# A change to a kernel

A Trainium2 kernel in Tile. Each change is traced through the code before it is run; then its result is given, and at the end why.

## The inputs

From the reference program:

~~~python
kernel_name = 'mk_gnn_preln_d1_gnn_r8_1a4c0d'
_drawn_inputs = setup_inputs
def setup_inputs(seed: int=0):
    np.random.seed(seed)
    _w = jnp.asarray
    def _rec_inputs():
        import jax
        import jax.numpy as jnp
        _gk = jax.random.key(seed)
        x = -0.0005121 + 1.001 * jax.random.normal(jax.random.fold_in(_gk, 1), (6250, 64), jnp.float32)
        _s = jax.random.randint(jax.random.fold_in(_gk, 2), (100000,), 0, 6250, jnp.int32)
        _d = jax.random.randint(jax.random.fold_in(_gk, 3), (100000,), 0, 6250, jnp.int32)
        _loop = jnp.arange(6250, dtype=jnp.int32)
        src = jnp.concatenate([_s, _d, _loop])
        dst = jnp.concatenate([_d, _s, _loop])
        _o = jnp.argsort(dst, stable=True)
        src = src[_o]
        dst = dst[_o]
        edge_attr_64 = -8.16379e-05 + 0.999858 * jax.random.normal(jax.random.fold_in(_gk, 12), (206250, 64), jnp.float32)
        return (x, src, dst, edge_attr_64)
    x, src, dst, edge_attr_64 = _rec_inputs()
    def _L0_gnn_setup():
        import jax, jax.numpy as jnp
        import numpy as np
        N_NODES = 6250
        N_EDGES = 200000
        HID = 64
        key = jax.random.key(seed)
        ks = jax.random.split(key, 8)
        node_feat = jax.random.normal(ks[0], (N_NODES, HID), dtype=jnp.float32)
        edge_feat = jax.random.normal(ks[1], (N_EDGES, HID), dtype=jnp.float32)
        src = jax.random.randint(ks[2], (N_EDGES,), 0, N_NODES, dtype=jnp.int32)
        dst = jax.random.randint(ks[3], (N_EDGES,), 0, N_NODES, dtype=jnp.int32)
        s1 = 1.0 / np.sqrt(HID)
        s2 = 1.0 / np.sqrt(2 * HID)
        W1 = jax.random.uniform(ks[4], (HID, 2 * HID), jnp.float32, -s1, s1)
        b1 = jax.random.uniform(ks[5], (2 * HID,), jnp.float32, -s1, s1)
        W2 = jax.random.uniform(ks[6], (2 * HID, HID), jnp.float32, -s2, s2)
        b2 = jax.random.uniform(ks[7], (HID,), jnp.float32, -s2, s2)
        return {'node_feat': node_feat, 'edge_feat': edge_feat, 'src': src, 'dst': dst, 'W1': W1, 'b1': b1, 'W2': W2, 'b2': b2}
    _L0_gnn_all = _L0_gnn_setup()
    _L0_gnn_in = {k: v for k, v in _L0_gnn_all.items() if k in ('W1', 'b1', 'W2', 'b2')}
    del _L0_gnn_all
    return {'x': x, 'src': src, 'dst': dst, 'edge_attr_64': edge_attr_64, 'L0_gnn_W1': _L0_gnn_in['W1'], 'L0_gnn_b1': _L0_gnn_in['b1'], 'L0_gnn_W2': _L0_gnn_in['W2'], 'L0_gnn_b2': _L0_gnn_in['b2']}
def setup_inputs(seed=0):
    import zlib
    import numpy as np
    out = dict(_drawn_inputs(seed))
    spreads = {}
    factors = {'L0_gnn_b1': 7.07, 'L0_gnn_b2': 3.761}
    for name, (base, spread) in spreads.items():
        noise = np.random.default_rng([zlib.crc32(name.encode()), seed]).standard_normal(out[name].shape)
        drawn = base * np.exp(spread * noise) if base else spread * noise
        out[name] = jnp.asarray(drawn.astype(out[name].dtype))
    for name, factor in factors.items():
        out[name] = (out[name] * factor).astype(out[name].dtype)
    return out
~~~

## The kernel

This version passes the check below. Parts that the changes do not touch are left out, as marked.

~~~python
from contextlib import ExitStack
import concourse.bass as bass
import concourse.tile as tile
from concourse import mybir
from concourse.bass import ds
from concourse.masks import make_identity
from concourse._compat import with_exitstack
F32 = mybir.dt.float32
BF16 = mybir.dt.bfloat16
I32 = mybir.dt.int32
I16 = mybir.dt.int16
AF = mybir.ActivationFunctionType
OP = mybir.AluOpType
AX = mybir.AxisListType
PSUM = bass.MemoryType.PSUM
P = 128
N = 6250
E = 206250
D = 64
# ... lines 20 to 22 left out
J = 8
G = -(-E // (P * J))
GN = 256
GB = 2
W = 42
CN = 42
JQ = 4
JP = 3
CT = JQ * JP
CE = CT * P
CQ = JP * P
QS = (0, 8, 19, 21)
WQ = 21
QP = 32
assert WQ <= QP and JQ * QP == 128 and QS[-1] + WQ == CN
# ... lines 38 to 44 stand in the diff
LO_BITS = 7
# ... lines 46 to 60 stand in the diff
FAR = 16383
ST = 6
STEPS = BT // ST
# ... lines 64 to 70 stand in the diff
NR = GN * P * J // L1 // P
# ... lines 72 to 87 stand in the diff
    dram = ctx.enter_context(tc.tile_pool(name="dram", bufs=1, space=bass.MemoryType.DRAM))
    ps = ctx.enter_context(tc.tile_pool(name="ps", bufs=2, space=PSUM))
    work = ctx.enter_context(tc.tile_pool(name="work", bufs=2))
    small = ctx.enter_context(tc.tile_pool(name="small", bufs=1))
    table = dram.tile([HI * P, D], F32, name="table")
    packed = dram.tile([QA * 2 * P * J, 1], I32, name="packed")
# ... lines 94 to 100 stand in the diff
    order = tc.manual_schedule()
    order.__enter__()
    firsts_i = small.tile([P, NR], I32, name="firsts_i")
    nc.sync.dma_start(firsts_i.unsqueeze(2), dst_g.rearrange("q h (r k) -> q (h r) k", k=L1)[:, :, 0:1])
    src = pr.tile([P, GA * J], I32, name="src")
    nc.scalar.dma_start(src, src_t[:, :GA * J])
    dstn = pr.tile([P, 2, P * J], I32, name="dstn")
    nc.sync.dma_start(dstn, dst_g)
    firstp_i = small.tile([1, GP], I32, name="firstp_i")
    nc.scalar.dma_start(firstp_i.rearrange("o (q h k) -> o q h k", h=2, k=1),
                        dst_g[GA // 2:G // 2, :, 0:1].unsqueeze(0))
    xl = consts.tile([P, HI + 1, D], F32, tag="x", name="xl")
    nc.sync.dma_start(xl[:, :HI - 1, :], x[:N - N % P, :].rearrange("(h l) d -> l h d", l=P))
    nc.gpsimd.memset(xl[:, HI - 1, :], 0.0)
    nc.sync.dma_start(xl[:N % P, HI - 1, :], x[N - N % P:, :])
# ... lines 116 to 132 left out
    nc.gpsimd.iota(iota_hw, pattern=[[HW, IC + 1]], base=0, channel_multiplier=0,
                   allow_small_or_imprecise_dtypes=True)
    iota_v = pr.tile([P, P], F32, name="iota_v")
    nc.gpsimd.iota(iota_v, pattern=[[V, P]], base=-HW, channel_multiplier=0,
                   allow_small_or_imprecise_dtypes=True)
    nfirst = small.tile([P, IC], F32, name="nfirst")
    nc.gpsimd.iota(nfirst, pattern=[[HW, IC]], base=0, channel_multiplier=V,
                   allow_small_or_imprecise_dtypes=True)
    ident = consts.tile([P, P], F32, name="ident")
    make_identity(nc, ident)
    iota = consts.tile([P, WR], F32, name="iota")
    nc.gpsimd.iota(iota, pattern=[[1, WR]], base=0, channel_multiplier=0,
                   allow_small_or_imprecise_dtypes=True)
    iota_lo = consts.tile([P, P], BF16, name="iota_lo")
    nc.gpsimd.iota(iota_lo, pattern=[[1, P]], base=0, channel_multiplier=0,
                   allow_small_or_imprecise_dtypes=True)
# ... lines 149 to 153 left out
    for k, of in enumerate((1.0 - W, 0.5, WQ - 0.5, SPAN - 0.5)):
        nc.gpsimd.memset(edge_w[:, k:k + 1], of)
    needed = small.tile([1, GP], F32, name="needed")
    nc.gpsimd.iota(needed, pattern=[[31, GP]], base=NEED_P, channel_multiplier=0,
                   allow_small_or_imprecise_dtypes=True)
    begins_i = pr.tile([P, NC], I32, name="begins_i")
    nc.gpsimd.iota(begins_i, pattern=[[CV, NC]], base=P, channel_multiplier=-1)
    row_e = small.tile([1, JQ], F32, name="row_e")
    nc.gpsimd.iota(row_e, pattern=[[CQ, JQ]], base=0, channel_multiplier=0, allow_small_or_imprecise_dtypes=True)
# ... lines 163 to 167 left out
    nc.gpsimd.iota(iota_q, pattern=[[CN, CQ]], base=CN - 1, channel_multiplier=0)
    select = consts.tile([P, W], F32, name="select")
    nc.gpsimd.memset(select, 1.0)
    for q in range(JQ):
        part = select[q * QP:(q + 1) * QP, :]
        nc.gpsimd.affine_select(part, part, pattern=[[1, W]], compare_op=OP.is_equal, fill=0.0, base=-QS[q],
                                channel_multiplier=-1)
        nc.gpsimd.affine_select(part, part, pattern=[[0, W]], compare_op=OP.is_ge, fill=0.0, base=WQ - 1,
                                channel_multiplier=-1)
# ... lines 177 to 193 left out
    nc.vector.tensor_tensor(less, rest.unsqueeze(2).to_broadcast([P, NR, P]),
                            iota_v.unsqueeze(1).to_broadcast([P, NR, P]), op=OP.is_lt)
    pf = ps.tile([P, IC], F32, tag="po", name="pf", bufs=1)
# ... lines 197 to 200 left out
    nc.vector.tensor_scalar(row, pf, float(P * NR - 1), 0.0, op0=OP.add, op1=OP.max)
    row_i = small.tile([P, IC], I32, name="row_i")
    nc.vector.tensor_copy(row_i, row)
    middle = small.tile([P, IC], F32, name="middle")
    nc.vector.tensor_scalar(middle, row, float(L1), float(L1 // 2), op0=OP.mult, op1=OP.add)
    nhalf = small.tile([P, IC], F32, name="nhalf")
    nc.vector.tensor_scalar(nhalf, nfirst, -1.0, 0.5, op0=OP.mult, op1=OP.add)
    def gather(rows, source, index, op=OP.bypass):
        nc.gpsimd.indirect_dma_start(out=rows, out_offset=None, in_=source,
                                     in_offset=bass.IndirectOffsetOnAxis(ap=index, axis=0), compute_op=op)
    first = small.tile([P, IC, 3], F32, name="first")
# ... lines 212 to 218 stand in the diff
            inrow = small.tile([P, L1], BF16, name="inrow", bufs=2)
            nc.scalar.activation(inrow, rows_of[i], AF.Sign, bias=nhalf[:, i:i + 1], accum_out=first[:, i, 1:2])
    def place(i0, n):
        to = first[:, i0:i0 + n, 0]
        nc.vector.scalar_tensor_tensor(to, first[:, i0:i0 + n, 1], -0.5, middle[:, i0:i0 + n],
                                       op0=OP.mult, op1=OP.add)
        nc.vector.tensor_scalar(first_i[:, i0:i0 + n], to, float(EA), None, op0=OP.min)
    rel = consts.tile([P, NT * RC, JQ, JP], BF16, name="rel")
    dst_p = consts.tile([P, GP, J], I32, name="dst_p")
    rel_p = dst_p.bitcast(F32)
    base_i = consts.tile([1, G], I32, name="base_i")
    row2 = small.tile([P, G], F32, name="row2")
    begins = small.tile([P, NC], F32, name="begins")
    starts_i = small.tile([1, NC], I32, name="starts_i")
    cols = small.tile([P, NT + 1], F32, name="cols")
    cols_i = small.tile([P, NT], I32, name="cols_i")
    known = {}
    def chunk_starts(c0, c1, tag="po", bufs=1):
        px = ps.tile([P, GN], F32, tag=tag, name="pstart", bufs=bufs)
        for i in range(IC):
            a, z = max(-(-i * P // CV), c0), min(-(-(i + 1) * P // CV), c1)
            if a < z:
                nc.tensor.matmul(px[:1, a - c0:z - c0], first[:, i, 0:1], begins[:, a:z], start=True, stop=True)
        known["s", c0] = px
    def chunk_rows(c0, c1):
        px = known.pop(("s", c0))
        s = starts[:, c0:c1]
        nc.vector.tensor_scalar(s, px[:1, :c1 - c0], float(G * P * J - CE), None, op0=OP.min)
        nc.vector.tensor_copy(starts_i[:, c0:c1], s)
    def chunk_columns(t0, t1, tag="po", bufs=1):
        px = ps.tile([P, NT + 1], F32, tag=tag, name="pcols", bufs=bufs)
        n = (t1 - t0) * RC
        assert n <= JP * RC
        quarters = late.tile([P, JP * RC, JQ], F32, tag="dstq", bufs=2, name="quarters")[0:1, :n]
        nc.vector.tensor_tensor(quarters, starts[:, t0 * RC:t1 * RC].unsqueeze(2).to_broadcast([1, n, JQ]),
                                row_e.unsqueeze(1).to_broadcast([1, n, JQ]), op=OP.add)
        rows = [(t, quarters[:, (t - t0) * RC:(t - t0 + 1) * RC, :]) for t in range(t0, t1)]
        if t0 == 0:
            rows.append((NT, row_n))
        for t, of in rows:
            nc.tensor.matmul(px[:, t:t + 1], of.rearrange("o c q -> o (c q)"), ones[0:1, 0:1], start=True, stop=True)
        known["t", t0] = px
    def chunk_index(t0, t1):
        px = known.pop(("t", t0))
        nc.vector.tensor_copy(cols_i[:, t0:t1], px[:, t0:t1])
        nc.vector.tensor_scalar(cols[:, t0:t1], px[:, t0:t1], -float(CN), float(CN * EA), op0=OP.mult, op1=OP.add)
        if t0 == 0:
            nc.vector.tensor_copy(cols[:, NT:], px[:, NT:])
    pvs = {}
    dsts = {}
    def fetch_dst(t):
        dsts[t] = late.tile([P, CQ], I32, tag="dstq", bufs=2, name="dstq")
        gather(dsts[t], dst_g.rearrange("q h (k o) -> (q h k) o", o=1), cols_i[:, t:t + 1])
    def chunk_nodes(t):
        dst = dsts.pop(t)
        relq = dst.bitcast(F32)
        nc.vector.tensor_scalar(relq, dst, cols[:, NT:], float(CN * RC * t), op0=OP.subtract, op1=OP.subtract)
        nc.vector.scalar_tensor_tensor(relq, iota_q, cols[:, t:t + 1], relq, op0=OP.subtract, op1=OP.max)
        known["n", t] = relq
    def chunk_turn(t):
        relq = known.pop(("n", t)).rearrange("r (p k) -> r k p", k=JP)
        pt = ps.tile([P, JP, P], F32, tag="po", name="pdst", bufs=1)
        for k in range(JP):
            nc.tensor.transpose(pt[:, k, :], relq[:, k, :], ident)
        nc.scalar.activation(rel[:, t * RC:(t + 1) * RC].rearrange("p c q k -> p (c q) k"),
                             pt.rearrange("p k r -> p r k"), AF.Copy)
# ... lines 285 to 289 left out
    for b in range(NW):
        c0, c1 = (start[b] // CN, min(start[b + 1], NS) // CN)
        units += [(b, c, min(c1 - c, GB)) for c in range(c0, c1, GB)]
    assert sum(n for _, _, n in units) == NC
    def load(u):
        if u >= len(units):
            return
        _, c, n = units[u]
        at = nc.values_load_multi_w_load_instructions(
            starts_i[0:1, c:c + n], engines=[mybir.EngineType.SP], min_val=0, max_val=G * P * J - CE,
            skip_runtime_bounds_check_because="sums of edges before, at most that by a min")[1]
        feats[u] = [work.tile([P, CT, D], F32, name="feat", bufs=4) for _ in range(n)]
        for k in range(n):
            nc.sync.dma_start(feats[u][k].rearrange("p (q k) d -> p q (k d)", q=JQ),
                              edge[ds(at[k], CE), :].rearrange("(q p k) d -> p q (k d)", p=P, k=JP))
    hot_of = {}
# ... lines 306 to 312 stand in the diff
                                iota[:, :WQ].unsqueeze(1).to_broadcast([P, n * CT, WQ]), op=OP.is_equal)
    def chunk_sum(u):
        n = units[u][2]
        hot, feat = hot_of.pop(u), feats.pop(u)
        for i in range(n):
            for k in range(JP):
                for q in range(JQ):
                    j = q * JP + k
                    nc.tensor.matmul(bank[q * QP:q * QP + WQ, i * D:(i + 1) * D], hot[:, i, j, :], feat[i][:, j, :],
                                     start=(k == 0), stop=(k == JP - 1))
        by_node[u] = work.tile([P, GB, D], F32, name="by_node")
        nc.scalar.activation(by_node[u][:, :n].rearrange("p c d -> p (c d)"), bank[:, :n * D], AF.Copy)
        load(u + 2)
    def chunk_place(u):
        b, c, n = units[u]
        o = (NX * V if b == SB else 0) - start[b]
        of = by_node.pop(u)
        for i in range(n):
            a = (c + i) * CN + o
            nc.tensor.matmul(pvs[b][0][i * D:(i + 1) * D, a:a + CN], of[:, i, :], select, start=False, stop=False)
    to_add = []
    done_at = [0] * G
    def add_sums():
        for g, pa in to_add:
            for b in range(GB):
                done_at[g + b] = max(made)
                to = agg[:, ds(bases.pop(g + b), W)]
                nc.vector.tensor_tensor(to, to, pa[:, b, :], op=OP.add)
# ... lines 341 to 356 stand in the diff
        got = nc.values_load_multi_w_load_instructions(
            base_i[0:1, g:g + n], engines=[mybir.EngineType.DVE], min_val=0, max_val=N - 1,
            skip_runtime_bounds_check_because="clamped to 0 .. N - 1 where base_i is written")[1]
        bases.update({g + i: got[i] for i in range(n)})
    xh = xl[:, :HI, :]
    stat = late.tile([P, 4, HI], F32, name="stat")
    mean, var, rs, t = (stat[:, k, :] for k in range(4))
    thirds = [(0, 16), (16, 32), (32, HI)]
    squares = {}
    def wide(a, h0, h1):
        return a[:, h0:h1].unsqueeze(2).to_broadcast([P, h1 - h0, D])
    def norm_mean():
        nc.vector.tensor_reduce(mean, xh, AX.X, OP.add)
        nc.vector.tensor_scalar(mean, mean, 1.0 / D, None, op0=OP.mult)
# ... lines 371 to 382 stand in the diff
    def norm_scale():
        nc.vector.reciprocal(rs, t)
        nc.vector.tensor_tensor(t, rs, rs, op=OP.mult)
        nc.vector.tensor_tensor(t, t, var, op=OP.mult)
        nc.vector.tensor_scalar(t, t, -0.5, 1.5, op0=OP.mult, op1=OP.add)
        nc.vector.tensor_tensor(rs, rs, t, op=OP.mult)
# ... lines 389 to 395 stand in the diff
        nc.vector.tensor_tensor(xh[:, h0:h1], xh[:, h0:h1], h3[:, h0:h1, :D], op=OP.subtract)
        nc.scalar.activation(h3[:, h0:h1, D:2 * D], xh[:, h0:h1], AF.Copy)
    def norm_c(k):
        h0, h1 = thirds[k]
        nc.vector.tensor_tensor(h3[:, h0:h1, 2 * D:], xh[:, h0:h1], h3[:, h0:h1, D:2 * D], op=OP.subtract)
    for i in range(6):
        fetch_row(i)
# ... lines 403 to 405 left out
    for h in range(2):
        pt = ps.tile([P, J, P], F32, tag="pc", name="psrc")
        for j in range(J):
            nc.tensor.transpose(pt[:GA // 2, j, :], srcv[:, :, h, j], ident)
        nc.scalar.activation(srcl[:GA // 2, h].rearrange("q p j -> q j p"), pt[:GA // 2], AF.Copy)
    firstp = small.tile([1, GP], F32, name="firstp")
    nc.vector.tensor_copy(firstp, firstp_i)
    pe = ps.tile([P, GP], F32, tag="po", name="pe", bufs=1)
# ... lines 414 to 416 left out
    nc.vector.tensor_scalar(begins, begins_i, 0, None, op0=OP.is_equal)
# ... lines 418 to 422 left out
    seek(0, 6)
    norm_mean()
    place(0, 3)
    for i in range(6, 11):
        fetch_row(i)
    for k in range(3):
        norm_center(k)
        seek(6 + k, 1)
    place(3, 3)
    for k in range(3):
# ... lines 433 to 439 stand in the diff
    nc.sync.dma_start(w1s[:D, :], w1)
    nc.sync.dma_start(w1s[D:, :], w1)
    w2s = consts.tile([HID, D], F32, name="w2s")
    nc.sync.dma_start(w2s, w2)
    b1s = consts.tile([HID, 1], F32, name="b1s")
    nc.sync.dma_start(b1s, b1.rearrange("(p o) -> p o", o=1))
    b2s = consts.tile([NP, D], F32, name="b2s")
    nc.sync.dma_start(b2s, b2.partition_broadcast(NP))
# ... lines 448 to 453 stand in the diff
    behind = small.tile([P, IC], F32, name="behind")
    words_of = {}
    def fetch_words(i0, n, p, index):
        words_of[i0] = late.tile([P, 2, SLOTS + 1], I32, name="words", bufs=2)
        for i in range(n):
            gather(words_of[i0][:p, i, :], packed[:, :], index[i])
    def fetch_pair(i0):
        n = min(2, IC - i0)
        fetch_words(i0, n, P, [first_i[:, i:i + 1] for i in range(i0, i0 + n)])
    unpacked = {}
    def unpack(i0, n, p, base):
        words = words_of.pop(i0)
        klo = late.tile([P, 2, SLOTS], I32, name="klo")
        khi = late.tile([P, 2, SLOTS + 1], I32, name="khi")
        nc.vector.tensor_scalar(klo[:p, :n], words[:p, :n, :SLOTS], P - 1, None, op0=OP.bitwise_and)
        nc.vector.tensor_scalar(khi[:p, :n], words[:p, :n], LO_BITS, None, op0=OP.logical_shift_right)
        klof = klo.bitcast(F32)
        nc.scalar.activation(klof[:p, :n], klo[:p, :n], AF.Copy)
        khif = late.tile([P, 2, SLOTS + 1], F32, name="khif")
        nc.vector.tensor_tensor(khif[:p, :n], khi[:p, :n], base.unsqueeze(2).to_broadcast([p, n, SLOTS + 1]),
                                op=OP.subtract)
        unpacked[i0] = klof, khif
    def turn(i0, n, p, cols):
        klof, khif = unpacked.pop(i0)
        pk = ps.tile([P, 2, 2, P], F32, tag="po", name="pk", bufs=1)
        for i in range(n):
            nc.tensor.transpose(pk[:, 0, i, :p], klof[:p, i, :], ident[:p, :p])
            nc.tensor.transpose(pk[:, 1, i, :p], khif[:p, i, :SLOTS], ident[:p, :p])
        pk = pk.rearrange("s k i p -> s k (i p)")
        for a, z, col in cols:
            nc.scalar.activation(keys[:, :, col:col + z - a, :],
                                 pk[:, :, a:z].unsqueeze(3).to_broadcast([P, 2, z - a, 2]), AF.Copy)
        if i0 < IC:
            nc.scalar.activation(behind[:, i0:i0 + n], khif[:, :n, SLOTS], AF.Copy)
    def unpack_pair(i0):
        n = min(2, IC - i0)
        unpack(i0, n, P, nbase[:, i0:i0 + n])
    def turn_pair(i0):
        n = min(2, IC - i0)
        end = min(n * P, NWIN - i0 * P)
        mid = min(max(SB * BT - i0 * P, 0), end)
        turn(i0, n, P, [(a, z, i0 * P + a + o) for a, z, o in ((0, mid, 0), (mid, end, NX)) if a < z])
    second_n = consts.tile([1, NX], I32, name="second_n")
    second_b = small.tile([NX, 1], F32, name="second_b")
    def second_flags():
        fl = small.tile([P, 3, IC], F32, name="fl")
        rank, tmp, one = (fl[:, k, :] for k in range(3))
        flag = small.tile([P, IC], BF16, name="flag")
        nc.vector.tensor_scalar(tmp, behind, 0.0, None, op0=OP.is_ge)
        nc.vector.scalar_tensor_tensor(flag, behind, float(SPAN), tmp, op0=OP.is_lt, op1=OP.mult)
        nc.vector.tensor_scalar(first[:, :, 2], first[:, :, 0], float(SLOTS), float(EA), op0=OP.add, op1=OP.min)
        nc.vector.tensor_scalar(first[:, :, 1], nbase, float(SPAN), None, op0=OP.add)
        nc.vector.tensor_scalar(one, nfirst, float(DUMP), None, op0=OP.subtract)
        prk = ps.tile([P, IC], F32, tag="po", name="prk", bufs=1)
        nc.tensor.matmul(prk, below, flag, start=True, stop=False)
        for i in range(IC - 1):
            nc.tensor.matmul(prk[:, i + 1:], onesb, flag[:, i:i + 1].to_broadcast([P, IC - 1 - i]),
                             start=False, stop=(i == IC - 2))
# ... lines 512 to 518 stand in the diff
        px, pn = pxn[:, :2], pxn[:, 2:]
        for i in range(IC):
            nc.tensor.matmul(px[:NX, :], pick[:, i, :], first[:, i, 1:3], start=(i == 0), stop=(i == IC - 1))
        for i in range(IC):
            nc.tensor.matmul(pn[:1, :], one[:, i:i + 1], pick[:, i, :], start=(i == 0), stop=(i == IC - 1))
        return lambda: second_words(px, pn)
    def second_words(px, pn):
        second_i = small.tile([NX, 1], I32, name="second_i")
        nc.vector.tensor_copy(second_i, px[:NX, 1:2])
        nc.vector.tensor_scalar(second_b, px[:NX, 0:1], float(SPAN), None, op0=OP.subtract)
        nc.vector.tensor_scalar(second_n, pn[:1, :], float(DUMP), float(DUMP), op0=OP.add, op1=OP.min)
        queue.insert(0, (WORDS_US / 2, lambda: fetch_words(IC, 1, NX, [second_i[:, :]])))
# ... lines 531 to 543 stand in the diff
        nc.vector.tensor_reduce(bad[:, 6:9], bad[:, :6].rearrange("p (n k) -> p n k", k=2), AX.X, OP.add)
        nc.vector.tensor_tensor(needed, row2[0:1, GA:], needed, op=OP.is_lt)
        nc.vector.tensor_reduce(found[:, 3:4], needed, AX.X, OP.max)
        pb = ps.tile([P, 3], F32, tag="po", name="pb", bufs=1)
        nc.tensor.matmul(pb, ones, bad[:, 6:9], start=True, stop=True)
        known["b"] = pb
    odd_i = small.tile([1, 1], I32, name="odd_i")
    def limits_found():
        pb = known.pop("b")
        nc.vector.tensor_scalar(found[:, 0:1], pb[:1, 0:1], 0.0, None, op0=OP.is_gt)
        nc.vector.tensor_scalar(found[:, 1:3], pb[:1, 1:3], 2.0 * EA, None, op0=OP.not_equal)
        nc.vector.tensor_reduce(found[:, 4:5], found[:, :4], AX.X, OP.add)
        nc.vector.tensor_copy(odd_i, found[:, 4:5])
# ... lines 557 to 563 stand in the diff
            for k, (hot, iota_k) in enumerate(zip(hots, (iota_lo, iota_key))):
                m = hot.shape[2] // 2
                nc.vector.tensor_tensor(
                    hot.rearrange("p t (m o) -> p t m o", o=2),
                    iota_k.rearrange("p (m o) -> p m o", o=2).unsqueeze(1).to_broadcast([P, 2 * ST, m, 2]),
                    keys[:, k, t:t + 2 * ST, :].unsqueeze(2).to_broadcast([P, 2 * ST, m, 2]), op=OP.is_equal)
        hot_lo, hot_key = (hot[:, s % 2 * ST:(s % 2 + 1) * ST, :] for hot in hots)
        pc = ps.tile([P, 2, 512], F32, tag="pc", name="pc")
        for j in range(ST):
            k, m = divmod(j, ST // 2)
            nc.tensor.matmul(pc[:, k, m * K:(m + 1) * K], hot_lo[:, j, :], hot_key[:, j, :K],
                             start=True, stop=True)
        nc.scalar.activation(
# ... lines 577 to 606 stand in the diff
        n = min(4, NX - k)
        node = nc.values_load_multi_w_load_instructions(
            second_n[0:1, k:k + n], engines=[mybir.EngineType.DVE], min_val=0, max_val=DUMP,
            skip_runtime_bounds_check_because="sums of a node's number and 0, at most DUMP by a min")[1]
        for j in range(n):
            to = agg[:, ds(node[j], V)]
            nc.vector.tensor_tensor(to, to, tail[:, (k + j) * V:(k + j + 1) * V], op=OP.add)
    xs = consts.tile([P, HI + 1, D], F32, tag="x", name="xs")[:NP].rearrange("p (b k) d -> p b k d", k=2)
    assert 2 * NB == HI + 1
    def residual(b0, b1):
        b = b0
        while b < b1:
            z = b + 1
            while z < b1 and pairs[z] == pairs[b]:
# ... lines 621 to 634 left out
        ph = ps.tile([P, BN], F32, tag="po", name="ph", bufs=1)
# ... lines 636 to 639 left out
        po = ps.tile([P, 2, D], F32, tag="po", name="po", bufs=1)
# ... lines 641 to 652 left out
    def load_h(g):
        parts_of[g] = work.tile([P, J, D], F32, name="pfeat", bufs=4)
        nc.sync.dma_start(parts_of[g].rearrange("p j d -> p (j d)"),
                          edge[g * P * J:(g + 1) * P * J, :].rearrange("(p j) d -> p (j d)", j=J))
    queue = []
    pool = [0.0]
    def fetch_h(g):
        if g not in parts_of:
            load_h(g)
        for j in range(J):
            queue.append((GATHER_US, lambda j=j: gather(
                parts_of[g][:, j, :], table[:, :], src_p[:, (g - GA) * J + j:(g - GA) * J + j + 1], OP.add)))
        queue.append((0.0, lambda: fetched.setdefault(g, pool[0])))
    fetched = {}
    def pool_until(us):
        while queue and pool[0] <= us:
            cost, f = queue.pop(0)
            pool[0] += cost
            f()
    def features_h(g):
        read_bases(g, GB)
        sum_groups(g, [parts_of.pop(g + b) for b in range(GB)])
        for b in range(GB):
            if g + 4 + b < G:
                fetch_h(g + 4 + b)
    fetch_pair(0)
    for g in range(GA, GA + 2):
        load_h(g)
    for i in range(11, IC):
# ... lines 682 to 687 stand in the diff
    chunk_columns(0, 2, "pc", 2)
    turn_pair(0)
    seek(9, 3)
# ... lines 691 to 740 stand in the diff
    def clock(n):
        return n * HEAD_US if n < STEPS else STEPS * HEAD_US + (n - STEPS) * STEP_US
# ... lines 743 to 749 stand in the diff
    def at(step, f, *a):
        later.setdefault(step, []).append(lambda: f(*a))
    def mlp(m, n):
        for k, f in ((0, mlp_hidden), (2, mlp_product), (6, mlp_add), (7, mlp_store)):
# ... lines 754 to 764 stand in the diff
        def f():
            add_sums()
            for m in range(NW, NB):
                if (start[m + 1] + 30) * (E / N) <= upto * P * J and m not in queued:
# ... lines 769 to 776 stand in the diff
        if b >= 2 and s == 5:
# ... lines 778 to 790 stand in the diff
        if n >= 3:
            if h_next < G and fetched.get(h_next + 1, 1e9) + LAND_US <= clock(n):
                features_h(h_next)
# ... lines 794 to 800 stand in the diff
        for f in later[n]:
            f()
    add_sums()
    add_products(NW - 2)
    rest = ready + [NW - 2]
    final = [u for u, unit in enumerate(units) if unit[0] == NW - 1]
    for u in final[:2]:
        chunk_hot(u)
    parts = max(2 * len(rest), len(final) + 1) + 2
    for k in range(parts):
        multiply(NW - 1, (k + 1) / parts if k < parts - 1 else 1.0 - 1.0 / HI)
        if k < len(final):
            if k + 2 < len(final):
                chunk_hot(final[k + 2])
            chunk_sum(final[k])
# ... lines 816 to 843 left out
    with tc.If(odd > 0):
# ... lines 845 to 848 left out
        for which in (OP.min, OP.max):
            nc.vector.tensor_reduce(top, dst2, AX.X, which)
            diag2 = work.tile([P, P, 2], F32, tag="feat", bufs=4, name="diag2")
            nc.vector.tensor_tensor(diag2, ident.unsqueeze(2).to_broadcast([P, P, 2]),
                                    top.unsqueeze(1).to_broadcast([P, P, 2]), op=OP.mult)
            pe2 = ps.tile([P, GN], F32, tag="po", name="pe2", bufs=1)
            nc.tensor.matmul(pe2, ones, diag2.rearrange("p q h -> p (q h)"), start=True, stop=True)
            if which == OP.min:
                nc.vector.tensor_copy(row2, pe2[:, :G])
                nc.vector.tensor_scalar(base_i, row2[0:1, :], 0.0, float(N - 1), op0=OP.max, op1=OP.min)
        wide = small.tile([1, G], F32, name="wide")
        nc.vector.tensor_tensor(wide, pe2[0:1, :G], row2[0:1, :], op=OP.subtract)
        wide_i = small.tile([1, G], I32, name="wide_i")
        nc.vector.tensor_scalar(wide_i, wide, float(WR), None, op0=OP.add)
        nc.vector.tensor_scalar(wide_i, wide_i, WR_BITS, None, op0=OP.arith_shift_right)
        with tc.For_i(0, G, 1) as g:
            feat = work.tile([P, J, D], F32, tag="pfeat", bufs=4, name="feat2")
            hsrc = work.tile([P, J, D], F32, tag="pfeat", bufs=4, name="hsrc")
            nc.sync.dma_start(feat.rearrange("p j d -> p (j d)"),
                              edge.rearrange("(g p j) d -> g p (j d)", p=P, j=J)[ds(g, 1), :, :]
# ... lines 869 to 874 stand in the diff
            nc.vector.tensor_tensor(left, dst_1, row2[:, ds(g, 1)].to_broadcast([P, J]), op=OP.subtract)
            for j in range(J):
                gather(hsrc[:, j, :], table[:, :], index[:, j:j + 1])
            first_n = nc.values_load(base_i[0:1, ds(g, 1)], engines=[mybir.EngineType.DVE],
                                     min_val=0, max_val=N - 1)
            more = nc.values_load(wide_i[0:1, ds(g, 1)], min_val=0, max_val=N // WR + 1)
            with tc.For_i(0, more, 1) as w:
                hot = work.tile([P, J, WR], F32, tag="hotr", bufs=1, name="hotr")
                nc.vector.tensor_tensor(hot, left.unsqueeze(2).to_broadcast([P, J, WR]),
                                        iota.unsqueeze(1).to_broadcast([P, J, WR]), op=OP.is_equal)
                nc.vector.tensor_scalar(left, left, float(WR), None, op0=OP.subtract)
                pr2 = ps.tile([D, WR], F32, tag="po", name="pr2", bufs=1)
                for j in range(J):
                    nc.tensor.matmul(pr2, feat[:, j, :], hot[:, j, :], start=(j == 0), stop=False)
                    nc.tensor.matmul(pr2, hsrc[:, j, :], hot[:, j, :], start=False, stop=(j == J - 1))
                at = nc.s_assert_within(first_n + w * WR, 0, N + W - 1)
# ... lines 891 to 894 left out
def kernel(x, src, dst, edge_attr_64, L0_gnn_W1, L0_gnn_b1, L0_gnn_W2, L0_gnn_b2):
# ... lines 896 to 919 left out
    args = [nc.dram_tensor(f"in_{k}", a.shape, mybir.dt.from_np(a.dtype), kind="ExternalInput").ap()
            for k, a in arrays.items()]
    args.append(nc.dram_tensor("out_y", (N, D), F32, kind="ExternalOutput").ap())
# ... lines 923 to 926 left out
~~~

## The check

Each version is built for the chip and then run in the instruction-level simulator with its race detector on. The run must end, and the outputs must be finite and agree with the reference within bounds. A version can fail by a data race, a semaphore race, a deadlock, NaN or inf, wrong values, a read of memory that it has not written, or a refusal by the build. The simulator fills memory that was never written with NaN and refuses most reads of bytes that still belong to an earlier tile. Tile gives a tile its slot at its first write; tiles of one tag take their slots in the order in which the code first writes them, while other ready work may be reordered; a deadlock over slots is found when the kernel is built.

## Change 1, to the kernel above

~~~diff
--- before.py
+++ after.py
@@ -38,7 +38,7 @@
 WR = 128
 WR_BITS = 7
 ACOLS = N + W + WR
-GP = 26
+GP = 24
 GA = G - GP
 EA = GA * P * J
 HI = 49
@@ -46,15 +46,15 @@
 V = 3
 SLOTS = 128
 K = V * HI
-NX = 14
+NX = 12
 BT = 84
 BN = V * BT
 NW = 22
-NWIN = NW * BT - NX
+NWIN = NW * BT
 NS = NWIN * V
 IC = -(-NWIN // P)
 NB = NW - (NS - N) // BN
-SB = 6
+SB = 8
 DST_BITS = 13
 KEY_BITS = DST_BITS - LO_BITS
 SPAN = V << KEY_BITS
@@ -64,7 +64,7 @@
 assert STEPS % 2 == 0
 NC = NS // CN
 CV = CN // V
-assert NC * CN == NS and BN % CN == 0 and NX * V == CN and CV * V == CN
+assert NC * CN == NS and BN % CN == 0 and CV * V == CN and NX % ST == 0
 RC = P // JQ
 NT = -(-NC // RC)
 L1 = 256
@@ -72,16 +72,16 @@
 QA = 96
 assert QA > GA // 2
 DUMP = N + 2
-HEAD_US = 2.0
-STEP_US = 1.45
-GATHER_US = 2.05
-WORDS_US = 2.5
+HEAD_US = 1.7
+STEP_US = 1.35
+GATHER_US = 2.12
+WORDS_US = 2.6
 LAND_US = 4.0
 NEED_P = N - 31 * GP - 6
 @with_exitstack
 def gnn_kernel(ctx: ExitStack, tc: tile.TileContext, x, src_t, dst_t, dst_g, edge, w1, b1, w2, b2, out):
     nc = tc.nc
-    start = [b * BN - (NX * V if b > SB else 0) for b in range(NB)] + [N]
+    start = [b * BN for b in range(NB)] + [N]
     pairs = [(start[b + 1] - start[b]) // 2 for b in range(NB)]
     assert max(pairs) == NP and 2 * sum(pairs) == N
     consts = ctx.enter_context(tc.tile_pool(name="consts", bufs=1))
@@ -94,7 +94,7 @@
     agg = consts.tile([P, ACOLS], F32, name="sums")
     keys = consts.tile([P, 2, NWIN + NX, 2], BF16, name="keys")
     h3 = consts.tile([P, HI, 3 * D], BF16, name="h3")
-    counts = [consts.tile([P, HI, BN], BF16, name="counts0")]
+    counts = [consts.tile([P, HI, BN + NX * V], BF16, name="counts0")]
     late = ctx.enter_context(tc.tile_pool(name="late", bufs=1))
     pools = [tc.tile_pool(name=n, bufs=1, reuse_waits="tile") for n in ("lists", "other")]
     pr = pools[0].__enter__()
@@ -212,7 +212,7 @@
     first_i = small.tile([P, IC], I32, name="first_i")
     rows_of = {}
     def fetch_row(i):
-        rows_of[i] = small.tile([P, L1], I32, name="rows", bufs=6)
+        rows_of[i] = small.tile([P, L1], I32, name="rows", bufs=5)
         gather(rows_of[i], dst_g.rearrange("q h (r k) -> (q h r) k", k=L1), row_i[:, i:i + 1])
     def seek(i0, n):
         for i in range(i0, i0 + n):
@@ -306,7 +306,7 @@
     by_node = {}
     def chunk_hot(u):
         _, c, n = units[u]
-        hot_of[u] = work.tile([P, 2688 // 4], F32, name="hot")[:, :GB * CT * WQ].rearrange("p (c j w) -> p c j w", c=GB, j=CT)
+        hot_of[u] = work.tile([P, GB, CT, WQ], F32, name="hot")
         nc.vector.tensor_tensor(hot_of[u][:, :n].rearrange("p c j w -> p (c j) w"),
                                 rel[:, c:c + n].rearrange("p c q k -> p (c q k)").unsqueeze(2)
                                 .to_broadcast([P, n * CT, WQ]),
@@ -341,16 +341,15 @@
         to_add.clear()
     def sum_groups(g, tiles):
         pa = bank[:, :GB * W].rearrange("p (b w) -> p b w", b=GB)
-        hot = work.tile([P, GB, J, W], F32, tag="hot", name="hotp")
-        nc.vector.tensor_tensor(hot, rel_p[:, g - GA:g - GA + GB, :].unsqueeze(3).to_broadcast([P, GB, J, W]),
-                                iota[:, :W].unsqueeze(1).unsqueeze(1).to_broadcast([P, GB, J, W]),
-                                op=OP.is_equal)
         for b in range(GB):
+            hot = work.tile([P, J, W], F32, tag="hot", name="hotp")
+            nc.vector.tensor_tensor(hot, rel_p[:, g - GA + b, :].unsqueeze(2).to_broadcast([P, J, W]),
+                                    iota[:, :W].unsqueeze(1).to_broadcast([P, J, W]), op=OP.is_equal)
             for j in range(J):
                 k = j % 2 * D
-                nc.tensor.matmul(pa[k:k + D, b, :], tiles[b][:, j, :], hot[:, b, j, :],
+                nc.tensor.matmul(pa[k:k + D, b, :], tiles[b][:, j, :], hot[:, j, :],
                                  start=(j < 2), stop=(j >= J - 2))
-        sum_p = work.tile([P, GB, W], F32, name="sum_p")
+        sum_p = work.tile([P, GB, W], F32, name="sum_p", bufs=1)
         nc.scalar.activation(sum_p, pa, AF.Copy)
         to_add.append((g, sum_p))
     def read_bases(g, n):
@@ -371,12 +370,13 @@
     def norm_center(k):
         h0, h1 = thirds[k]
         nc.vector.tensor_tensor(xh[:, h0:h1], xh[:, h0:h1], wide(mean, h0, h1), op=OP.subtract)
-        part = late.tile([P, HI // 3 + 1, D], F32, name="part", bufs=2)
-        nc.scalar.activation(part[:, :h1 - h0], xh[:, h0:h1], AF.Square)
+        part = counts[0].rearrange("p h n -> p (h n)").bitcast(F32)[:, h0 * D:h1 * D]
+        part = part.rearrange("p (h d) -> p h d", d=D)
+        nc.scalar.activation(part, xh[:, h0:h1], AF.Square)
         squares[k] = part
     def norm_var(k):
         h0, h1 = thirds[k]
-        nc.vector.tensor_reduce(var[:, h0:h1], squares.pop(k)[:, :h1 - h0], AX.X, OP.add)
+        nc.vector.tensor_reduce(var[:, h0:h1], squares.pop(k), AX.X, OP.add)
     def norm_root():
         nc.vector.tensor_scalar(var, var, 1.0 / D, EPS, op0=OP.mult, op1=OP.add)
         nc.scalar.activation(t, var, AF.Sqrt)
@@ -389,7 +389,7 @@
     def norm_h(k):
         h0, h1 = thirds[k]
         nc.vector.scalar_tensor_tensor(xh[:, h0:h1], xh[:, h0:h1], 0.0, wide(rs, h0, h1), op0=OP.max, op1=OP.mult)
-        nc.sync.dma_start(table[h0 * P:h1 * P, :].rearrange("(h l) d -> l h d", l=P), xh[:, h0:h1])
+        nc.sync.dma_start(table.rearrange("(l h) d -> l h d", l=P)[:, h0:h1, :], xh[:, h0:h1])
         nc.scalar.activation(h3[:, h0:h1, :D], xh[:, h0:h1], AF.Copy)
     def norm_b(k):
         h0, h1 = thirds[k]
@@ -433,7 +433,7 @@
         norm_var(k)
     norm_root()
     pools[0].__exit__(None, None, None)
-    counts.append(ctx.enter_context(pools[1]).tile([P, HI, BN], BF16, name="counts1"))
+    counts.append(ctx.enter_context(pools[1]).tile([P, HI, BN + NX * V], BF16, name="counts1"))
     nbase = small.tile([P, IC], F32, name="nbase")
     nc.vector.tensor_scalar(nbase, nfirst, float(1 << KEY_BITS), None, op0=OP.mult)
     w1s = consts.tile([P, HID], F32, name="w1s")
@@ -448,6 +448,10 @@
     src_p = consts.tile([P, GP * J], I32, name="src_p")
     nc.sync.dma_start(src_p, src_t[:, GA * J:])
     nc.sync.dma_start(dst_p, dst_t.rearrange("p (g j) -> p g j", j=J)[:, GA:, :])
+    def table_rows(index, tmp):
+        nc.vector.tensor_scalar(tmp, index, LO_BITS, None, op0=OP.logical_shift_right)
+        nc.vector.tensor_scalar(index, index, P - 1, None, op0=OP.bitwise_and)
+        nc.vector.scalar_tensor_tensor(index, index, float(HI), tmp, op0=OP.mult, op1=OP.add)
     def find_groups():
         nc.vector.tensor_scalar(base_i[:, GA:], row2[0:1, GA:], 0.0, float(N - 1), op0=OP.max, op1=OP.min)
         nc.vector.tensor_tensor(rel_p, dst_p, row2[:, GA:].unsqueeze(2).to_broadcast([P, GP, J]), op=OP.subtract)
@@ -512,7 +516,7 @@
         return lambda: second_ranks(flag, prk, rank, one)
     def second_ranks(flag, prk, rank, one):
         nc.vector.scalar_tensor_tensor(rank, prk, 1.0, flag, op0=OP.add, op1=OP.mult)
-        pick = late.tile([P, IC, NX], F32, tag="part", bufs=2, name="pick")
+        pick = late.tile([P, IC, NX], F32, tag="part", name="pick")
         nc.vector.tensor_tensor(pick, rank.unsqueeze(2).to_broadcast([P, IC, NX]),
                                 iota[:, 1:NX + 1].unsqueeze(1).to_broadcast([P, IC, NX]), op=OP.is_equal)
         pxn = ps.tile([P, 2 + NX], F32, tag="po", name="pxn", bufs=1)
@@ -531,13 +535,13 @@
     bad = small.tile([P, 9], F32, name="bad")
     found = small.tile([1, 5], F32, name="found")
     def outside(k):
-        over = late.tile([P, 2048], BF16, tag="part", name="over", bufs=2)[:, :GP * J]
+        over = late.tile([P, NWIN + NX], BF16, tag="part", name="over")[:, :GP * J]
         nc.scalar.activation(over, rel_p.rearrange("p g j -> p (g j)"), AF.Relu, scale=1.0 if k else -1.0,
                              bias=edge_w[:, 0:1] if k else 0.0, accum_out=bad[:, k:k + 1])
     def inside(n):
         which, k = divmod(n, 2)
         a = (keys[:, 1, :, 0], rel[:, :NC].rearrange("p c q k -> p (c q k)"))[which]
-        over = late.tile([P, 2048], BF16, tag="part", name="over", bufs=2)[:, :a.shape[1]]
+        over = late.tile([P, NWIN + NX], BF16, tag="part", name="over")[:, :a.shape[1]]
         nc.scalar.activation(over, a, AF.Sign, scale=-1.0 if k else 1.0,
                              bias=edge_w[:, (1, 3 - which)[k]:(2, 4 - which)[k]], accum_out=bad[:, n + 2:n + 3])
     def limits():
@@ -557,7 +561,7 @@
     made = [0, 0]
     hots = []
     def count(b, s):
-        t = b * BT + s * ST
+        t = b * BT + s * ST + (NX if b > SB else 0)
         if s % 2 == 0:
             hots[:] = [work.tile([P, 2 * ST, P], BF16, name="hot_lo"),
                        work.tile([P, 2 * ST, K + 1], BF16, name="hot_key")]
@@ -577,30 +581,39 @@
             counts[b % 2][:, :, s * ST * V:(s + 1) * ST * V].rearrange("p h (k m) -> p h k m", k=2),
             pc[:, :, :ST // 2 * K].rearrange("p k (m h) -> p h k m", h=HI), AF.Copy)
     def open_pv(b, clear=False):
-        pvs[b] = [ps.tile([P, GN], F32, tag="pv", name="pv")[:, :BN], 0, clear]
+        pvs[b] = [ps.tile([P, 512], F32, tag="pv", name="pv")[:, :BN + (NX * V if b == SB else 0)], 0, clear, 0, HI]
         if clear:
             nc.tensor.matmul(pvs[b][0], onesb, zerob.to_broadcast([P, BN]), start=True, stop=False)
     def multiply(b, upto):
         if b not in pvs:
             open_pv(b)
-        pv, done, clear = pvs[b]
+        done = pvs[b][1]
         while done < 2 * HI and (done + max(done - HI, 0) * -0.5) < upto * 1.5 * HI:
-            h = done % HI
-            if done < HI:
-                nc.tensor.matmul(pv, h3[:, h, :2 * D], counts[b % 2][:, h, :], start=(h == 0 and not clear), stop=False)
-            else:
-                k = h % 2 * D
-                nc.tensor.matmul(pv[k:k + D, :], h3[:, h, 2 * D:], counts[b % 2][:, h, :], start=False,
-                                 stop=(h >= HI - 2))
+            product(b, done)
             done += 1
         pvs[b][1] = done
+    def multiply_to(b, wide, narrow):
+        for k, n in ((3, wide), (4, HI + narrow)):
+            while pvs[b][k] < n:
+                product(b, pvs[b][k])
+                pvs[b][k] += 1
+        pvs[b][1] = pvs[b][3] + pvs[b][4] - HI
+    def product(b, i):
+        pv, _, clear = pvs[b][:3]
+        h = i % HI
+        of = counts[b % 2][:, h, :pv.shape[1]]
+        if i < HI:
+            nc.tensor.matmul(pv, h3[:, h, :2 * D], of, start=(h == 0 and not clear), stop=False)
+        else:
+            k = h % 2 * D
+            nc.tensor.matmul(pv[k:k + D, :], h3[:, h, 2 * D:], of, start=False, stop=(h >= HI - 2))
     tail = work.tile([P, NX * V], F32, name="tail", bufs=1)
     def add_products(b):
-        pv, done, _ = pvs.pop(b)
+        pv, done = pvs.pop(b)[:2]
         assert done == 2 * HI
         o = NX * V if b == SB else 0
         at = agg[:, start[b]:]
-        nc.vector.tensor_tensor(at[:, :BN - o], at[:, :BN - o], pv[:, o:], op=OP.add)
+        nc.vector.tensor_tensor(at[:, :BN], at[:, :BN], pv[:, o:], op=OP.add)
         if b == SB:
             nc.vector.tensor_copy(tail, pv[:, :o])
     def add_seconds(k):
@@ -682,6 +695,8 @@
         fetch_row(i)
     place(6, 3)
     chunk_starts(0, 2 * RC, "pc", 2)
+    src_hi = late.tile([P, NWIN + NX], BF16, tag="part", name="src_hi").bitcast(I32)[:, :GP * J]
+    table_rows(src_p, src_hi)
     unpack_pair(0)
     chunk_rows(0, 2 * RC)
     load(0)
@@ -691,50 +706,51 @@
     norm_scale()
     chunk_index(0, 2)
     fetch_dst(0)
-    fetch_dst(1)
+    for k in range(3):
+        norm_h(k)
+    load(1)
+    for g in range(GA + 2, GA + 4):
+        load_h(g)
     todo = {}
     def then(k, f):
         todo[k] = f()
     before = {
-        0: [lambda: norm_h(0)],
-        1: [lambda: norm_h(1), lambda: seek(12, 3)],
-        2: [lambda: norm_h(2), lambda: load(1), lambda: load_h(GA + 2), lambda: load_h(GA + 3),
-            lambda: [fetch_h(g) for g in range(GA, GA + 4)]],
-        3: [lambda: chunk_nodes(0), lambda: place(9, 3)],
-        4: [lambda: place(12, 3), lambda: chunk_turn(0), lambda: open_pv(0, True)],
-        6: [lambda: norm_b(0)],
-        8: [lambda: norm_b(1)],
-        10: [lambda: norm_b(2)],
-        11: [find_groups, lambda: chunk_nodes(1)],
-        12: [lambda: chunk_turn(1)],
+        1: [lambda: seek(12, 3), lambda: chunk_nodes(0)],
+        2: [lambda: [fetch_h(g) for g in range(GA, GA + 4)], lambda: chunk_turn(0)],
+        3: [lambda: place(9, 3), lambda: open_pv(0, True)],
+        5: [lambda: place(12, 3)],
+        7: [lambda: norm_b(0)],
+        9: [lambda: norm_b(1)],
+        11: [lambda: norm_b(2)],
+        13: [find_groups],
         15: [lambda: norm_c(0)],
         17: [lambda: norm_c(1)],
         19: [lambda: norm_c(2)],
         52: [lambda: chunk_starts(2 * RC, NC)],
         56: [lambda: chunk_rows(2 * RC, NC), lambda: chunk_columns(2, NT)],
         60: [lambda: chunk_index(2, NT)],
-        61: [lambda: then(0, second_flags)],
-        64: [lambda: then(1, todo[0])],
-        68: [lambda: todo[1]()],
-        76: [lambda: unpack(IC, 1, NX, second_b)],
-        78: [lambda: turn(IC, 1, NX, [(0, NX, SB * BT)])],
-        88: [lambda: outside(0)],
-        90: [lambda: outside(1)],
-        104: [lambda: inside(0)],
-        106: [lambda: inside(1)],
-        108: [lambda: inside(2)],
-        110: [lambda: inside(3)],
-        114: [limits],
-        118: [limits_found],
+        84: [lambda: then(0, second_flags)],
+        87: [lambda: then(1, todo[0])],
+        91: [lambda: todo[1]()],
+        102: [lambda: unpack(IC, 1, NX, second_b)],
+        104: [lambda: turn(IC, 1, NX, [(0, NX, SB * BT)])],
+        110: [lambda: outside(0)],
+        112: [lambda: outside(1)],
+        116: [lambda: inside(0)],
+        118: [lambda: inside(1)],
+        120: [lambda: inside(2)],
+        122: [lambda: inside(3)],
+        126: [limits],
+        130: [limits_found],
     }
-    assert SB * STEPS > 78
+    assert SB * STEPS > 104
     for k in range(1, (IC + 1) // 2):
-        n = 6 * k
-        before.setdefault(n - 2, []).append(lambda k=k: queue.insert(0, (WORDS_US, lambda: fetch_pair(2 * k))))
-        before.setdefault(n + 6, []).append(lambda k=k: unpack_pair(2 * k))
-        before.setdefault(n + 7, []).append(lambda k=k: turn_pair(2 * k))
-    for t in range(2, NT):
-        n = 80 + 4 * t
+        n = 12 + 10 * k
+        before.setdefault(n - 10, []).append(lambda k=k: queue.insert(0, (WORDS_US, lambda: fetch_pair(2 * k))))
+        before.setdefault(n, []).append(lambda k=k: unpack_pair(2 * k))
+        before.setdefault(n + 1, []).append(lambda k=k: turn_pair(2 * k))
+    for t in range(1, NT):
+        n = 24 if t == 1 else 60 + 6 * t
         before.setdefault(n, []).append(lambda t=t: queue.insert(0, (GATHER_US, lambda: fetch_dst(t))))
         before.setdefault(n + 8, []).append(lambda t=t: chunk_nodes(t))
         before.setdefault(n + 9, []).append(lambda t=t: chunk_turn(t))
@@ -743,7 +759,12 @@
     for i, b in enumerate(range(0, NB, 5)):
         before.setdefault(60 + 12 * i, []).append(lambda b=b: residual(b, b + 5))
         before.setdefault(70 + 12 * i, []).append(lambda b=b: add_b2(b, b + 5))
-    last = NW * STEPS
+    steps = [(b, s) for b in range(NW) for s in range(STEPS + (NX // ST if b == SB else 0))]
+    first_step = [steps.index((b, 0)) for b in range(NW)]
+    last = len(steps)
+    SUMS, PLACES = (3, 7, 11), (7, 11, 13)
+    narrow_at = sorted(set(SUMS + PLACES))
+    wide_at = [s for s in range(1, STEPS) if s not in narrow_at]
     ready = []
     queued = set()
     later = {}
@@ -754,11 +775,15 @@
             at(n + k, f, m)
     for u, (b, c, _) in enumerate(units):
         i = u - min(v for v in range(u + 1) if units[v][0] == b)
-        n = (b + 1) * STEPS + 1 + 4 * i if b else 5 + 3 * i
-        if b < NW - 1:
-            at(n, chunk_hot, u)
-            at(n, chunk_sum, u)
-            at(n + 1, chunk_place, u)
+        if b == 0:
+            at(5 + 3 * i, chunk_hot, u)
+            at(5 + 3 * i, chunk_sum, u)
+            at(6 + 3 * i, chunk_place, u)
+        elif b < NW - 1:
+            n = first_step[b + 1]
+            at(n + PLACES[i], chunk_place, u)
+            at(n + SUMS[i], chunk_hot, u)
+            at(n + SUMS[i], chunk_sum, u)
     h_next = GA
     def add_later(n):
         upto = h_next
@@ -769,8 +794,7 @@
                     queued.add(m)
                     ready.append(m)
         at(n, f)
-    for n in range(last):
-        b, s = divmod(n, STEPS)
+    for n, (b, s) in enumerate(steps):
         for f in before.get(n, []):
             f()
         count(b, s)
@@ -778,13 +802,17 @@
             add_products(b - 2)
             if b - 2 > SB:
                 ready.append(b - 2)
-        if b >= 1 and s >= 1:
+        if b == 1 and s >= 1:
             multiply(b - 1, s / (STEPS - 1))
-        if b - 2 == SB and 6 <= s < 10:
+        if b >= 2 and 1 <= s < STEPS:
+            if b - 1 not in pvs:
+                open_pv(b - 1)
+            multiply_to(b - 1, *(-(-HI * sum(k <= s for k in of) // len(of)) for of in (wide_at, narrow_at)))
+        if b - 2 == SB and 6 <= s < 6 + -(-NX // 4):
             add_seconds((s - 6) * 4)
-            if s == 9:
+            if s == 5 + -(-NX // 4):
                 ready[:0] = range(SB + 1)
-        if s in (0, 7) and ready:
+        if s in (0, 8) and ready:
             mlp(ready.pop(0), n)
         for f in later.pop(n, []):
             f()
@@ -794,7 +822,7 @@
                 h_next += GB
                 add_later(n + 5)
             if n == 3:
-                pool[0] = clock(n)
+                pool[0] = clock(n - 1)
             pool_until(clock(n) + LAND_US)
     pool_until(2 * last * STEP_US)
     for n in sorted(later):
@@ -869,6 +897,8 @@
                               .rearrange("o p f -> (o p) f"))
             index = work.tile([P, J], I32, name="index", bufs=1)
             nc.sync.dma_start(index, src_t[:, ds(g * J, J)])
+            index_hi = work.tile([P, J], I32, name="index_hi", bufs=1)
+            table_rows(index, index_hi)
             dst_1 = work.tile([P, J], I32, name="dst_1", bufs=1)
             nc.sync.dma_start(dst_1, dst_t[:, ds(g * J, J)])
             left = work.tile([P, J], F32, name="left", bufs=1)
~~~

### Trace

1. Hunks in order.
 - Constants: `GP` 26→24, `NX` 14→12, `NWIN = NW * BT`, `SB` 6→8, new `_US` figures, `start[b] = b * BN`.
 - `counts` grow to `BN + NX * V`; tag `rows` bufs 6→5; tag `hot` is reshaped.
 - `sum_groups` makes one `hotp` per group, and `sum_p` gets bufs=1.
 - `norm_center` squares into `counts[0]`; tag `part` becomes one slot.
 - `table` row order changes, with `table_rows` for the indices.
 - `count` offset; `open_pv` and `add_products` widths; `product` and `multiply_to` are new.
 - The `before` table is retimed: pair turns, `fetch_dst`, seconds, limits. The main loop runs over `steps`.

2. Constants. G=202, GA=178, EA=182272, NWIN=1848, NS=5544, IC=15, NC=132, NT=5. NB = 22-(-706//252) = 25, so 2*NB=50=HI+1. `units` has 3 per b, total 66 of up to 2 chunks, sum 132. `dst_g[GA//2:G//2]` is 89..101, 12 rows of 2 = 24 = GP. The asserts that are printed hold.

3. Does the larger SB batch fill its columns? For b=8 there are 14+12//6=16 steps of 18 columns = 288 = BN+36. `count` takes t = 672+6s, which reads the 12 seconds and then 84 windows. Later b add NX, matching `(mid, end, NX)` in `turn_pair`. `pv` is 512 F32, one bank. `product` reads `:pv.shape[1]`, 252 or 288. `add_products` takes `pv[:, o:]`, 252 wide. This closes.

4. Table order. A node n = h*128+l is stored at row l*49+h by `"(l h) d -> l h d"`. `table_rows` forms (n & 127)*49 + (n >> 7), the same row, for `src_p` and for `index` in the fallback loop. `src_hi` takes 192 of 930 I32 columns. The `norm_h` calls now precede the first `fetch_h`. Correct.

5. Squares in `counts[0]`: bitcast gives 49*144=7056 F32 columns, and 49*64=3136 are used. Each third is written by ACT before `norm_var` reads it, and `count(0, ...)` overwrites later in the same tracked tile. Closed.

6. `multiply_to`. `wide_at` begins at s=1, so `product(b, 0)` with `start=True` comes first; narrow products start at s=3. At s=13 both counters are full, so `done == 2 * HI`. The last `chunk_place` falls at s=13 in `later`, after a `stop=True`, with `start=False`. The Trainium skill's PSUM page says setting `last_mm` has no observable effect on hardware, so there it still adds. No failure in value on hardware.

7. `rows` with 5 slots. `for i in range(6): fetch_row(i)` writes a sixth tile before `seek(0, 6)`. Row 5's gather must wait for the ACT read of row 0. On the printed lines GpSimd waits for ACT, and ACT does not visibly need that gather first; lines 403 to 405 are left out. By itself this is a stall and not a proven cycle. Likewise rows 9 to 14 are six tiles until `seek(9, 3)`.

8. PSUM tag `po` has bufs=1 everywhere, so spans from write to last read that cross on the engine order have to be checked for a cycle. Pair turns are now at n+1 = 13+10k: 23, 33, 43, 53, 63, 73, 83. Formerly they ended at 49. `chunk_starts` writes `pstart` at 52, and `chunk_rows` reads it at 56. The turn at 53 asks for `po` in between. Does that cycle? PE stalls at the step-53 transposes until DVE reaches `chunk_rows` at 56. DVE before that point builds hots at step 54, in the slot of step 50, whose matmuls at 50 and 51 are already issued. It also does `chunk_hot` at 53, in a slot freed by the sum at 45 unless groups intervene. So DVE reaches 56 and the stall ends, if each engine keeps only its own order.

9. The second `po` overlap. `second_flags` is at 84, `second_ranks` at 87, `second_words` at 91. `chunk_turn(t)` is at 60+6t+9: 81, 87, 93 for t=2, 3, 4. In `before[87]` the literal entry comes first and `setdefault(87, []).append` puts `chunk_turn(3)` behind it. So at 87 the code writes `pxn` (tag `po`), then `pdst` (tag `po`, bufs=1). `pxn` is last read by `second_words` on DVE at 91. Before the change the spans were 61 to 68 for the seconds and 97, 101, 105 for these turns, so no crossing occurred.

10. Follow PE and DVE from there.
 - PE at 87: `pxn` matmuls, then the `pdst` transposes, which wait until `pxn` is released; only after them come `count(87)`'s matmuls.
 - DVE at 88 (b=6, s=4): hots in the slot of step 84, free after `count(85)`.
 - DVE at 90 (s=6): `hot_lo` and `hot_key`, two slots in `work`, need the slot of step 86. That pair is read by `count(86)` and by `count(87)`, through `s % 2 * ST`.
 - DVE at 91: `second_words`, behind the hots of 90.
 
 So DVE's write at 90 waits for PE `count(87)`; `count(87)` stands behind the `pdst` transposes; those wait for the DVE reads at 91; those stand behind the write at 90. The circle is closed.

11. Can reordering open it? If the scheduler could move `count(87)` ahead of the waiting transposes, or `second_words` ahead of the hots of 90, it would dissolve. The code enters `tc.manual_schedule()` before all of this, and the whole step table exists to fix each engine's order; where it exits is not printed. Tiles of tag `po` are first written in code order, so `pdst` cannot pass `pxn` harmfully, but the freedom of other work under that mode is not shown. Under code order the cycle holds on every run, since none of the waits depends on data.

12. Remaining places. `dstq`: fetches at 24, 72, 78, 84, with turns at 33, 81, 87, 93. `dst` 4 takes the slot freed at 81, so two slots do. `words`: the seconds are queued at 91 and unpacked at 102, turned at 104, and step 112 reads them. `over` is 1860 wide, matching `keys`; `rel` needs 132*12=1584. `part` holds `src_hi`, `pick`, `over` in turn. The `pb` span 126 to 130 precedes any `mlp`, as `ready` fills only once b reaches SB+2. `sum_p` with one slot is drained by `add_later(n + 5)`, while pairs of groups arrive about 25 steps apart. These close.

13. Weighing. Arithmetic, table order and widths hold. The oversubscribed `rows` and the crossing at 52 to 56 are stalls if engines run independently, but would also be slot deadlocks under a strict global order. The crossing at 87 to 91 is a cycle even with independent in-order engines, through the two `hot_lo` slots. The forecast is a slot deadlock found at the build; the doubt lies in how much the manual schedule may reorder.

Verdict before the run: it deadlocks (chance of passing: 27 in 100).

### Result

The version deadlocked.

~~~text
DeadlockException: Deadlock detected!
Tile feat_2972 (needed by I-2974, InstDMACopy from kernel.py::303) is waiting for a slot of tag 'feat' (without tag= or offset=, a tile's tag is its name) of pool 'work' (bufs=4); all of that tag's slots are held by feat_2619, feat_2620, feat_2740, feat_2741.
Tile pdst_2913 (needed by I-2914, InstMatmult from kernel.py::282) is waiting for a slot of tag 'po' of pool 'ps' (bufs=1); all of that tag's slots are held by pxn_2882.
Tile hot_lo_3014 (needed by I-3016, InstTensorTensor from kernel.py::570) is waiting for a slot of tag 'hot_lo' (without tag= or offset=, a tile's tag is its name) of pool 'work' (bufs=2); all of that tag's slots are held by hot_lo_2862, hot_lo_2979.
If the tiles on a line above must be live at the same time, raise bufs= for their tag or give some of them another tag.
  line 953, in kernel: with tile.TileContext(nc) as tc:
~~~

## Why change 1 failed

Another version passed the same check. Against the failing version (the hunks that bear on the fault; 4 others are left out):

~~~diff
--- before.py
+++ after.py
@@ -726,14 +726,14 @@
         15: [lambda: norm_c(0)],
         17: [lambda: norm_c(1)],
         19: [lambda: norm_c(2)],
-        52: [lambda: chunk_starts(2 * RC, NC)],
-        56: [lambda: chunk_rows(2 * RC, NC), lambda: chunk_columns(2, NT)],
-        60: [lambda: chunk_index(2, NT)],
-        84: [lambda: then(0, second_flags)],
-        87: [lambda: then(1, todo[0])],
-        91: [lambda: todo[1]()],
-        102: [lambda: unpack(IC, 1, NX, second_b)],
-        104: [lambda: turn(IC, 1, NX, [(0, NX, SB * BT)])],
+        64: [lambda: chunk_starts(2 * RC, NC)],
+        68: [lambda: chunk_rows(2 * RC, NC), lambda: chunk_columns(2, NT)],
+        71: [lambda: chunk_index(2, NT)],
+        92: [lambda: then(0, second_flags)],
+        95: [lambda: then(1, todo[0])],
+        99: [lambda: todo[1]()],
+        107: [lambda: unpack(IC, 1, NX, second_b)],
+        109: [lambda: turn(IC, 1, NX, [(0, NX, SB * BT)])],
         110: [lambda: outside(0)],
         112: [lambda: outside(1)],
         116: [lambda: inside(0)],
@@ -743,14 +743,14 @@
         126: [limits],
         130: [limits_found],
     }
-    assert SB * STEPS > 104
+    assert SB * STEPS > 109
     for k in range(1, (IC + 1) // 2):
         n = 12 + 10 * k
         before.setdefault(n - 10, []).append(lambda k=k: queue.insert(0, (WORDS_US, lambda: fetch_pair(2 * k))))
         before.setdefault(n, []).append(lambda k=k: unpack_pair(2 * k))
         before.setdefault(n + 1, []).append(lambda k=k: turn_pair(2 * k))
     for t in range(1, NT):
-        n = 24 if t == 1 else 60 + 6 * t
+        n = 24 if t == 1 else 64 + 4 * t
         before.setdefault(n, []).append(lambda t=t: queue.insert(0, (GATHER_US, lambda: fetch_dst(t))))
         before.setdefault(n + 8, []).append(lambda t=t: chunk_nodes(t))
         before.setdefault(n + 9, []).append(lambda t=t: chunk_turn(t))
~~~

The cause is overlapping lives in tag `po`, which has one slot. At step 87 `before[87]` first runs `87: [lambda: then(1, todo[0])]`, whose `second_ranks` writes `pxn`. It then runs the appended `chunk_turn(3)` (60 + 6·3 + 9 = 87), which needs `po` for `pdst`. `pxn` is last read by `second_words` at 91.

On PE the transposes stand ahead of `count(87)`, which reads the second half of the hots written at 86 (likely `hot_lo_2862`). On DVE the hots of 90 (likely `hot_lo_3014`) need that slot and stand ahead of `second_words`. So `pdst` waits for 91, 91 stands behind 90, 90 waits for `count(87)`, and that stands behind `pdst`. `feat_2972` is likely a victim: the `chunk_sum` of step 87, which frees its slots, is queued behind `pdst` too.

The deciding rule, that a tile waits for a free slot of its tag, is in the message; the cycle comes from the code. The earlier passing kernel kept the seconds at 61 to 68 and these turns at 97, 101 and 105. The repair puts the turns at 81, 85 and 89 (`64 + 4 * t`) and the seconds at 92, 95 and 99, so the lives no longer cross. That is a cure.

On a chip. The build stops while the instructions are being ordered, so no program exists and nothing reaches a chip.

The trace in hindsight. The forecast was right; steps 9 and 10 decided it, and the message names the same `pxn`, `pdst` and `hot_lo` tiles. The result settles step 11's doubt: no reordering opened the cycle.

Step 12 leaves out a path in "`ready` fills only once b reaches SB+2": `f` in `add_later` also runs `ready.append(m)`, by `upto` and not by b. For m = 22 it needs `upto` of 188, (5796 + 30)·33 against 1024 per group. By the printed `_US` costs that is reached at about step 149 and `f` runs five steps later, after step 142, where b becomes SB+2; so the order that step 12 gives for `pb` and `mlp` holds, though the code ties this path to the gathers and not to b.

Steps 7 and 13 hedge on `rows` and on 52 to 56. The message names neither. The repair moves that span to 64 to 68, between turns at 63 and 73; its printed hunks do not show `rows`. Steps 7 and 11 lean on left-out lines.

To carry over. When a step table is retimed, list for each one-slot tag the step of every tile's first write and last read, and see that no other tile of that tag is written between them. Where two lives cross, follow each engine's order through the other tags, here the two `hot_lo` slots, to see whether the wait closes into a cycle.
